# A change to a kernel

A Trainium2 kernel in Tile for eight cores. Each change is traced through the code before it is run; then its result is given, and at the end why.

## The inputs

From the reference program:

~~~python
kernel_name = 'mk_prb_d1_jaxref_r2_76ea37'
_drawn_inputs = setup_float32
def setup_float32(seed: int=0):
    np.random.seed(seed)
    _w = jnp.asarray
    def _L0_attn_setup():
        import jax, jax.numpy as jnp
        import numpy as np
        HEADS = 8
        KS = 4
        ST = 2
        key = jax.random.key(0)
        k1, k2, k3, k4 = jax.random.split(key, 4)
        B, L, C = (8, 1024, 512)
        s = C ** (-0.5)
        x = jax.random.normal(k1, (B, L, C), dtype=jnp.float32)
        w_qkv = jax.random.normal(k2, (C, 3 * C), dtype=jnp.float32) * s
        w_out = jax.random.normal(k3, (C, C), dtype=jnp.float32) * s
        b_out = jax.random.normal(k4, (C,), dtype=jnp.float32)
        return {'x': x, 'w_qkv': w_qkv, 'w_out': w_out, 'b_out': b_out}
    _L0_attn_in = _L0_attn_setup()
    def _L0_ffn_setup():
        import jax, jax.numpy as jnp
        import numpy as np
        BLOCK = 16
        _GRID = jnp.array([0.0, 0.5, 1.0, 1.5, 2.0, 3.0, 4.0, 6.0], dtype=jnp.float32)
        _MID = jnp.array([0.25, 0.75, 1.25, 1.75, 2.5, 3.5, 5.0], dtype=jnp.float32)
        def fp4_quant_dequant(x):
            shape = x.shape
            xb = x.reshape(shape[:-1] + (shape[-1] // BLOCK, BLOCK))
            scale = jnp.max(jnp.abs(xb), axis=-1, keepdims=True) / 6.0
            scale = jnp.maximum(scale, jnp.float32(1e-12))
            xn = xb / scale
            idx = jnp.searchsorted(_MID, jnp.abs(xn))
            q = _GRID[idx] * jnp.sign(xn) * scale
            return q.reshape(shape)
        def fp4_linear(x, w):
            xq = fp4_quant_dequant(x)
            wq = fp4_quant_dequant(w)
            return jnp.einsum('bsk,nk->bsn', xq, wq)
        key = jax.random.key(0)
        k1, k2, k3, k4 = jax.random.split(key, 4)
        H, I = (512, 1408)
        x = jax.random.normal(k1, (4, 2048, H), dtype=jnp.float32)
        w_gate = jax.random.normal(k2, (I, H), dtype=jnp.float32) * 0.02
        w_up = jax.random.normal(k3, (I, H), dtype=jnp.float32) * 0.02
        w_down = jax.random.normal(k4, (H, I), dtype=jnp.float32) * 0.02
        return {'x': x, 'w_gate': w_gate, 'w_up': w_up, 'w_down': w_down}
    _L0_ffn_in = _L0_ffn_setup()
    _d = {'L0_attn_x': _L0_attn_in['x'], 'L0_attn_w_qkv': _L0_attn_in['w_qkv'], 'L0_attn_w_out': _L0_attn_in['w_out'], 'L0_attn_b_out': _L0_attn_in['b_out'], 'L0_ffn_w_gate': _L0_ffn_in['w_gate'], 'L0_ffn_w_up': _L0_ffn_in['w_up'], 'L0_ffn_w_down': _L0_ffn_in['w_down']}
    _x0 = _d['L0_attn_x']
    _d['L0_attn_x'] = jax.random.normal(jax.random.fold_in(jax.random.key(0), 1), (8, 1024, 512), dtype=_x0.dtype)
    del _x0
    return _d
def setup_float32(seed=0):
    import zlib
    import numpy as np
    out = dict(_drawn_inputs(seed))
    spreads = {}
    factors = {}
    for name, (base, spread) in spreads.items():
        noise = np.random.default_rng([zlib.crc32(name.encode()), seed]).standard_normal(out[name].shape)
        drawn = base * np.exp(spread * noise) if base else spread * noise
        out[name] = jnp.asarray(drawn.astype(out[name].dtype))
    for name, factor in factors.items():
        out[name] = (out[name] * factor).astype(out[name].dtype)
    return out
def setup_inputs():
    return {k: jnp.asarray(v).astype(jnp.bfloat16) for k, v in setup_float32(0).items()}
~~~

## The kernel

This version passes the check below.

~~~python
import concourse.bass as bass
import concourse.tile as tile
from concourse import mybir
A = mybir.AluOpType
AF = mybir.ActivationFunctionType
AX = mybir.AxisListType
bf = mybir.dt.bfloat16
f32 = mybir.dt.float32
f16 = mybir.dt.float16
u16 = mybir.dt.uint16
_CORES = ("core_a", "core_b", "hbm")
SCALE = 512.0 ** -0.5
EPS = 1e-5
def input_shard_spec():
    return {
        "L0_attn_x": (_CORES, None, None),
        "L0_ffn_w_gate": (_CORES, None),
        "L0_ffn_w_up": (_CORES, None),
        "L0_ffn_w_down": (_CORES, None),
    }
def kernel(tc: tile.TileContext, ins: dict, outs: list) -> None:
    nc = tc.nc
    V, S, G, T = nc.vector, nc.scalar, nc.gpsimd, nc.tensor
    x = ins["L0_attn_x"].rearrange("b (t p) c -> p (b t) c", p=128)
    wqkv = ins["L0_attn_w_qkv"].rearrange("(k p) n -> p k n", p=128)
    wout = ins["L0_attn_w_out"].rearrange("(k p) n -> p k n", p=128)
    bout = ins["L0_attn_b_out"]
    wg, wu, wd = ins["L0_ffn_w_gate"], ins["L0_ffn_w_up"], ins["L0_ffn_w_down"]
    ov = outs[0].rearrange("b (t p) c -> p b t c", p=128)
    groups = [list(range(8))]
    with (
        tc.sbuf_pool(name="cst", bufs=1) as P,
        tc.sbuf_pool(name="wk", bufs=2) as WK,
        tc.psum_pool(name="ps", bufs=2) as PS,
    ):
        X = P.tile([128, 8, 512], bf, name="X")
        W = P.tile([128, 4, 1536], bf, name="W")
        WO = P.tile([128, 4, 512], bf, name="WO")
        WLQ = P.tile([128, 8192], bf, name="WLQ", tag="P64")
        WL, WQ = WLQ[:, 0:2240], WLQ[:, 2240:4480]
        y_w = WLQ[:, 4480:6720].bitcast(f16).rearrange("p (b e) -> p b e", e=16)
        bb = P.tile([128, 512], bf, name="bb")
        nc.sync.dma_start(out=X[:, 0, :], in_=x[:, 0, :])
        nc.sync.dma_start(out=WL[:, 0:512], in_=wg[0:128, :])
        nc.sync.dma_start(out=WL[0:48, 512:1024], in_=wg[128:176, :])
        nc.sync.dma_start(out=WL[48:128, 512:1024], in_=wu[0:80, :])
        nc.sync.dma_start(out=WL[0:96, 1024:1536], in_=wu[80:176, :])
        nc.sync.dma_start(out=WL[96:128, 1024:1536], in_=wu[0:32, :])
        nc.sync.dma_start(out=WL[0:64, 1536:2240], in_=wd[:, 0:704])
        nc.sync.dma_start(out=WL[64:128, 1536:2240], in_=wd[:, 704:1408])
        nc.sync.dma_start(out=X[:, 1, :], in_=x[:, 1, :])
        nc.sync.dma_start(out=W[:, :, 1024:1536], in_=wqkv[:, :, 1024:1536])
        for t in range(2, 8):
            nc.sync.dma_start(out=X[:, t, :], in_=x[:, t, :])
        nc.sync.dma_start(out=W[:, :, 0:1024], in_=wqkv[:, :, 0:1024])
        nc.sync.dma_start(out=bb[:], in_=bout[:].partition_broadcast(128))
        nc.sync.dma_start(out=WO[:], in_=wout)
        ident = P.tile([128, 128], bf, name="ident")
        G.memset(ident[:], 0.0)
        G.affine_select(out=ident[:], in_=ident[:], pattern=[[-1, 128]], compare_op=A.not_equal,
                        fill=1.0, base=0, channel_multiplier=1)
        eps = P.tile([128, 1], f32, name="eps")
        V.memset(eps[:], EPS)
        hot = P.tile([128, 32], f32, name="hot")
        G.memset(hot[:], 1.0)
        G.affine_select(out=hot[:], in_=hot[:], pattern=[[-4, 32]], compare_op=A.is_ge,
                        fill=0.0, base=0, channel_multiplier=1)
        G.affine_select(out=hot[:], in_=hot[:], pattern=[[4, 32]], compare_op=A.is_ge,
                        fill=0.0, base=3, channel_multiplier=-1)
        hot8 = P.tile([128, 8], f32, name="hot8")
        V.tensor_reduce(out=hot8[:], in_=hot[:].rearrange("p (c g) -> p g c", g=8), axis=AX.X, op=A.add)
        hot16 = P.tile([128, 16], f32, name="hot16")
        V.tensor_reduce(out=hot16[:], in_=hot[:].rearrange("p (c g) -> p g c", g=16), axis=AX.X, op=A.add)
        mneg = P.tile([128, 64, 8], bf, name="mneg")
        V.tensor_scalar(out=mneg[:], in0=hot8[:].unsqueeze(1).to_broadcast([128, 64, 8]),
                        scalar1=1.0, scalar2=1e30, op0=A.subtract, op1=A.mult)
        m01 = P.tile([128, 16, 4], bf, name="m01")
        V.tensor_copy(out=m01[:], in_=hot16[:].unsqueeze(2).to_broadcast([128, 16, 4]))
        r4 = P.tile([128, 4, 32], f32, name="r4")
        G.memset(r4[:], 0.0)
        G.affine_select(out=r4[:], in_=r4[:], pattern=[[-1, 4], [-4, 32]], compare_op=A.not_equal,
                        fill=1.0, base=0, channel_multiplier=1)
        res = P.tile([128, 4], f32, name="res")
        V.tensor_reduce(out=res[:], in_=r4[:], axis=AX.X, op=A.add)
        wide = P.tile([128, 136], bf, name="wide")
        G.memset(wide[:], 0.0)
        G.affine_select(out=wide[:], in_=wide[:], pattern=[[-1, 136]], compare_op=A.not_equal,
                        fill=1.0, base=4, channel_multiplier=1)
        sel = P.tile([128, 4, 136], bf, name="sel")
        for j in range(4):
            V.tensor_scalar(out=sel[:, j, :], in0=wide[:], scalar1=res[:, j:j + 1], scalar2=None, op0=A.mult)
        def quant(dst, src, nb, tag):
            am = WK.tile([128, nb], f32, name="am", tag="am" + tag, bufs=1 if tag == "w" else 2)
            V.tensor_reduce(out=am[:], in_=src.rearrange("p (b e) -> p b e", e=16), axis=AX.X,
                            op=A.max, apply_absolute_value=True)
            b1 = 1 if tag == "w" else 2
            ti = WK.tile([128, nb], f32, name="ti", tag="ti" + tag, bufs=b1)
            V.tensor_scalar(out=ti[:], in0=am[:], scalar1=2.0 ** 14 / 6.0, scalar2=2.0 ** 14 * 1e-12,
                            op0=A.mult, op1=A.max)
            iv = WK.tile([128, nb], f32, name="iv", tag="iv" + tag, bufs=b1)
            V.reciprocal(out=iv[:], in_=ti[:])
            y = y_w if tag == "w" else WK.tile([128, nb, 16], f16, name="y", tag="y" + tag, bufs=b1)
            V.tensor_tensor(out=y[:], in0=src.rearrange("p (b e) -> p b e", e=16),
                            in1=iv[:].unsqueeze(2).to_broadcast([128, nb, 16]), op=A.mult)
            yb = y[:].rearrange("p b e -> p (b e)").bitcast(u16)
            V.tensor_scalar(out=yb, in0=yb, scalar1=255, scalar2=None, op0=A.add)
            V.tensor_scalar(out=yb, in0=yb, scalar1=0xFE00, scalar2=None, op0=A.bitwise_and)
            G.tensor_tensor(out=dst.rearrange("p (b e) -> p b e", e=16), in0=y[:],
                            in1=ti[:].unsqueeze(2).to_broadcast([128, nb, 16]), op=A.mult)
        xnT = P.tile([128, 4, 1024], bf, name="xnT")
        xqT = P.tile([128, 4, 1024], bf, name="xqT")
        def layernorm(t):
            st = WK.tile([128, 6], f32, name="st")
            V.bn_stats(out=st[:], in_=X[:, t, :])
            mv = WK.tile([128, 2], f32, name="mv")
            V.bn_aggr(out=mv[:], in_=st[:])
            sd = WK.tile([128, 1], f32, name="sd")
            S.activation(out=sd[:], in_=mv[:, 1:2], func=AF.Sqrt, bias=eps[:], scale=1.0)
            rs = WK.tile([128, 1], f32, name="rs")
            V.reciprocal(out=rs[:], in_=sd[:])
            xn = WK.tile([128, 512], bf, name="xn", bufs=8)
            V.tensor_scalar(out=xn[:], in0=X[:, t, :], scalar1=mv[:, 0:1], scalar2=rs[:],
                            op0=A.subtract, op1=A.mult)
            tp = PS.tile([128, 8, 128], bf, name="tp")
            for k in range(4):
                T.transpose(tp[:, k, :], xn[:, 128 * k:128 * k + 128], ident[:])
            S.copy(out=xnT[:, :, 128 * t:128 * t + 128], in_=tp[:, 0:4, :])
            return xn
        def xquant(t, xn):
            xq = WK.tile([128, 512], bf, name="xq")
            quant(xq[:], xn[:], 32, "x")
            tp = PS.tile([128, 8, 128], bf, name="tp")
            for k in range(4):
                T.transpose(tp[:, k, :], xq[:, 128 * k:128 * k + 128], ident[:])
            S.copy(out=xqT[:, :, 128 * t:128 * t + 128], in_=tp[:, 0:4, :])
        xns = {0: layernorm(0)}
        quant(WQ, WL, 140, "w")
        GUs = P.tile([128, 4, 352], bf, name="GUs")
        WDs = P.tile([128, 11, 64], bf, name="WDs")
        GU = P.tile([128, 8, 4, 352], bf, name="GU")
        WD = P.tile([128, 8, 11, 64], bf, name="WD")
        for rt in range(3):
            n = 128 if rt < 2 else 96
            tp = PS.tile([128, 8, 128], bf, name="tp")
            for k in range(4):
                T.transpose(tp[:, k, :], WQ[:, 512 * rt + 128 * k:512 * rt + 128 * k + 128], ident[:])
            V.tensor_copy(out=GUs[:, :, 128 * rt:128 * rt + n], in_=tp[:, 0:4, 0:n])
        tp = PS.tile([128, 8, 128], bf, name="tp")
        for m in range(5):
            T.transpose(tp[:, m, :], WQ[:, 1536 + 128 * m:1664 + 128 * m], ident[:])
        for hh in range(2):
            T.transpose(tp[64 * hh:64 * hh + 64, 5, 0:64], WQ[64 * hh:64 * hh + 64, 2176:2240],
                        ident[64 * hh:64 * hh + 64, 64 * hh:64 * hh + 64])
        V.tensor_copy(out=WDs[:, 0:10, :].rearrange("p (h m) f -> p h m f", h=2),
                      in_=tp[:, 0:5, :].rearrange("p m (h f) -> p h m f", h=2))
        V.tensor_copy(out=WDs[:, 10, :], in_=tp[:, 5, 0:64])
        for dst, src, pat in ((GU, GUs, "R p k f -> S p R k f"), (WD, WDs, "R p k f -> S p R k f")):
            with tc.collective(replica_groups=groups, shared_outs=[dst[:]], sems=1) as cc:
                inc = cc.remote_dma_broadcast_einops(dst[:], src[:], remote_sem=cc.sems[0], repeat=pat)
                cc.wait_inc(cc.sems[0], inc, acquire=[dst[:]])
        xb = P.tile([128, 8, 512], f32, name="xb")
        cnt = P.tile([128, 3], f32, name="cnt")
        G.memset(cnt[:], 2.0)
        G.memset(cnt[0:2, 0:1], 1.0)
        G.affine_select(out=cnt[:, 2:3], in_=cnt[:, 2:3], pattern=[[0, 1]], compare_op=A.is_ge,
                        fill=1.0, base=125, channel_multiplier=-1)
        bc = P.tile([128, 3, 512], bf, name="bc")
        for c in range(3):
            G.tensor_scalar(out=bc[:, c, :], in0=bb[:], scalar1=cnt[:, c:c + 1], scalar2=1.0,
                            op0=A.mult, op1=A.mult)
        for t in range(8):
            c = 0 if t == 0 else 2 if t == 7 else 1
            G.tensor_tensor(out=xb[:, t, :], in0=X[:, t, :], in1=bc[:, c, :], op=A.add)
        QK = P.tile([128, 2, 4, 1032], bf, name="QK", tag="QK")
        VE = P.tile([128, 8, 512], bf, name="VE")
        VO = P.tile([128, 8, 512], bf, name="VO")
        G.memset(QK[:, :, :, 1024:1032], 0.0)
        G.memset(VO[96:128, 7, :], 0.0)
        for t in range(1, 8):
            xns[t] = layernorm(t)
        for u in range(4):
            pr = PS.tile([128, 2, 512], f32, name="pr")
            for a in range(2):
                t = 2 * u + a
                for k in range(4):
                    T.matmul(pr[:, a, :], lhsT=xnT[:, k, 128 * t:128 * t + 128], rhs=W[:, k, 1024:1536],
                             start=k == 0, stop=k == 3)
            S.copy(out=VE[:, 2 * u:2 * u + 2, :], in_=pr[:])
        nc.sync.dma_start(out=VO[0:126, :, :], in_=VE[2:128, :, :])
        nc.sync.dma_start(out=VO[126:128, 0:7, :], in_=VE[0:2, 1:8, :])
        for hf in range(2):
            for hp in range(4):
                pr = PS.tile([128, 2, 512], f32, name="pr")
                for a in range(2):
                    for k in range(4):
                        T.matmul(pr[:, a, :], lhsT=W[:, k, 512 * a + 128 * hp:512 * a + 128 * hp + 128],
                                 rhs=xnT[:, k, 512 * hf:512 * hf + 512], start=k == 0, stop=k == 3)
                S.copy(out=QK[:, :, hp, 512 * hf:512 * hf + 512], in_=pr[:])
        for t in range(8):
            xquant(t, xns[t])
        oT = P.tile([128, 4, 1024], bf, name="oT")
        P64 = P.tile([128, 2, 64, 16, 4], bf, name="P64", tag="P64")
        for hf in range(2):
            Sc = WK.tile([128, 64, 4], f32, name="Sc")
            for ps in range(2):
                pr = PS.tile([128, 2, 512], f32, name="pr")
                for hb in range(2):
                    T.matmul(pr[:, hb, :], lhsT=ident[:], rhs=mneg[:].rearrange("p a b -> p (a b)"),
                             start=True, stop=False, skip_group_check=True)
                for tl in range(4):
                    for hp in range(4):
                        for hb in range(2):
                            for b in range(4):
                                t0 = 512 * hf + 128 * tl + 32 * b + 2 * ps
                                c0 = (tl * 4 + hp) * 32
                                T.matmul(
                                    pr[32 * b:32 * b + 32, hb, c0:c0 + 32].rearrange("p (i g) -> p i g", i=4),
                                    lhsT=QK[64 * hb:64 * hb + 64, 0, hp, t0:t0 + 32],
                                    rhs=QK[64 * hb:64 * hb + 64, 1, hp, t0:t0 + 32].rearrange("p (g i) -> p i g", i=4),
                                    start=False, stop=True, skip_group_check=True)
                V.tensor_reduce(out=Sc[:, 32 * ps:32 * ps + 32, :].rearrange("p t i -> p (t i)"),
                                in_=pr[:].rearrange("p h (n g) -> p (h n) g", g=8), axis=AX.X, op=A.max)
            mx = WK.tile([128, 64], f32, name="mx")
            V.tensor_reduce(out=mx[:], in_=Sc[:], axis=AX.X, op=A.max)
            V.tensor_tensor(out=Sc[:], in0=Sc[:], in1=mx[:].unsqueeze(2).to_broadcast([128, 64, 4]), op=A.subtract)
            Ex = WK.tile([128, 64, 4], f32, name="Ex")
            S.activation(out=Ex[:], in_=Sc[:], func=AF.Exp, scale=SCALE)
            sm = WK.tile([128, 64], f32, name="sm")
            V.tensor_reduce(out=sm[:], in_=Ex[:], axis=AX.X, op=A.add)
            V.reciprocal(out=sm[:], in_=sm[:])
            Pc = WK.tile([128, 4, 64], bf, name="Pc")
            V.tensor_tensor(out=Pc[:].rearrange("p i t -> p t i"), in0=Ex[:],
                            in1=sm[:].unsqueeze(2).to_broadcast([128, 64, 4]), op=A.mult)
            pt = PS.tile([128, 512], f32, name="acc")
            ptv = pt[:, 0:256].rearrange("p (t j) -> p t j", j=4)
            for j in range(4):
                for i in range(4):
                    o = 4 - (i - j)
                    T.matmul(ptv[:, :, j], lhsT=sel[:, j, o:o + 128], rhs=Pc[:, i, :],
                             start=i == 0, stop=i == 3)
            PTb = WK.tile([128, 64, 4], bf, name="PTb")
            V.tensor_copy(out=PTb[:], in_=ptv)
            V.tensor_tensor(out=P64[:, hf, :, :, :],
                            in0=PTb[:].unsqueeze(2).to_broadcast([128, 64, 16, 4]),
                            in1=m01[:].unsqueeze(1).to_broadcast([128, 64, 16, 4]), op=A.mult)
        for ps in range(2):
            vt = VE if ps == 0 else VO
            for tp2 in range(4):
                pr = PS.tile([128, 2, 512], f32, name="pr")
                for tl2 in range(2):
                    t = 2 * tp2 + tl2
                    hf, tl = t // 4, t % 4
                    for hp in range(4):
                        for hb in range(2):
                            for r in range(2):
                                c0 = (tl2 * 4 + hp) * 64
                                ti = ((ps * 2 + hb) * 4 + tl) * 4 + hp
                                T.matmul(pr[64 * hb:64 * hb + 64, r, c0:c0 + 64],
                                         lhsT=vt[64 * r:64 * r + 64, t, 128 * hp + 64 * hb:128 * hp + 64 * hb + 64],
                                         rhs=P64[64 * r:64 * r + 64, hf, ti, :, :].rearrange("p g j -> p (g j)"),
                                         start=True, stop=True, skip_group_check=True)
                for tl2 in range(2):
                    t = 2 * tp2 + tl2
                    src = pr[:, :, 256 * tl2:256 * tl2 + 256].rearrange("p r (h q) -> p h r q", h=4)
                    if ps == 0:
                        S.copy(out=oT[:, :, 128 * t:128 * t + 128].rearrange("p h (r q) -> p h r q", r=2), in_=src)
                    elif t < 7:
                        d = oT[:, :, 128 * t + 2:128 * t + 130].rearrange("p h (r q) -> p h r q", r=2)
                        V.tensor_tensor(out=d, in0=src, in1=d, op=A.add)
                    else:
                        for r, n in ((0, 64), (1, 60)):
                            d = oT[:, :, 898 + 64 * r:898 + 64 * r + n]
                            V.tensor_tensor(out=d, in0=src[:, :, r, 0:n], in1=d, op=A.add)
        EV = P.tile([128, 2, 8, 512], bf, name="EV", tag="QK")
        for t in range(8):
            tok = slice(128 * t, 128 * t + 128)
            h = WK.tile([128, 1408], bf, name="h")
            for c in range(4):
                pr = PS.tile([128, 2, 512], f32, name="pr")
                for k in range(4):
                    for a in range(2):
                        T.matmul(pr[:, a, 0:352].rearrange("p (r f) -> p r f", r=2),
                                 lhsT=xqT[:, k, tok], rhs=GU[:, 2 * c:2 * c + 2, k, 176 * a:176 * a + 176],
                                 start=k == 0, stop=k == 3)
                s = WK.tile([128, 352], bf, name="s")
                S.activation(out=s[:], in_=pr[:, 0, 0:352], func=AF.Silu)
                V.tensor_tensor(out=h[:, 352 * c:352 * c + 352], in0=pr[:, 1, 0:352], in1=s[:], op=A.mult)
            hq = h
            quant(hq[:], h[:], 88, "h")
            hT = WK.tile([128, 11, 128], bf, name="hT")
            hq2 = hq[:].rearrange("p (h f) -> p h f", h=2)
            for part in (range(0, 6), range(6, 11)):
                tp = PS.tile([128, 8, 128], bf, name="tp")
                for n, ch in enumerate(part):
                    if ch < 10:
                        T.transpose(tp[:, n, :], hq2[:, ch // 5, 128 * (ch % 5):128 * (ch % 5) + 128], ident[:])
                    else:
                        for hh in range(2):
                            T.transpose(tp[64 * hh:64 * hh + 64, n, :], hq2[:, hh, 640:704], ident[:])
                if part[0] == 0:
                    V.tensor_copy(out=hT[:, 0:6, :], in_=tp[:, 0:6, :])
                else:
                    S.copy(out=hT[:, 6:11, :], in_=tp[:, 0:5, :])
            acc = PS.tile([128, 512], f32, name="acc")
            for hp in range(4):
                T.matmul(acc[:], lhsT=oT[:, hp, tok], rhs=WO[:, hp, :], start=hp == 0, stop=False)
            for ch in range(11):
                T.matmul(acc[:].rearrange("p (r f) -> p r f", r=8), lhsT=hT[:, ch, :], rhs=WD[:, :, ch, :],
                         start=False, stop=ch == 10)
            ot = WK.tile([128, 512], bf, name="ot")
            V.tensor_tensor(out=ot[:], in0=acc[:], in1=xb[:, t, :], op=A.add)
            ev = EV[:, t % 2, :, :]
            with tc.collective(replica_groups=groups, shared_outs=[ev], sems=1) as cc:
                inc = cc.remote_dma_broadcast_einops(ev, ot[:], remote_sem=cc.sems[0], repeat="R p f -> S p R f")
                cc.wait_inc(cc.sems[0], inc, acquire=[ev])
            nc.sync.dma_start(out=ov[:, :, t, :], in_=ev)
~~~

## The check

Each version is built for the chip and then run in the instruction-level simulator with its race detector on. The run must end, and the outputs must be finite and agree with the reference within bounds. A version can fail by a data race, a semaphore race, a deadlock, NaN or inf, wrong values, a read of memory that it has not written, or a refusal by the build. The simulator fills memory that was never written with NaN and refuses most reads of bytes that still belong to an earlier tile. Tile gives a tile its slot at its first write; tiles of one tag take their slots in the order in which the code first writes them, while other ready work may be reordered; a deadlock over slots is found when the kernel is built. The race detector takes semaphore waits and drains, with what follows from them, as order. Queue order serves between TensorE's matmuls and transposes, except in the row-tile case below; on another engine it does not order a compute instruction's write after an earlier compute instruction's read, whatever the distance. It also counts as data races, when nothing orders them, two engines on one PSUM bank and 32-partition quadrant, reads included; two matmuls from different row tiles of one tiling mode into one bank and quadrant; and two Pool instructions in which different Q7 cores both read or both write the same 16 partitions, the cores being counted from each operand's start partition. A wait on an engine's compute instruction covers its earlier compute instructions. Most reads of SBUF or PSUM bytes last written under another tensor's name are refused, padding included.

## Change 1, to the kernel above

~~~diff
--- before.py
+++ after.py
@@ -38,29 +38,27 @@
         WO = P.tile([128, 4, 512], bf, name="WO")
         WLQ = P.tile([128, 8192], bf, name="WLQ", tag="P64")
         WL, WQ = WLQ[:, 0:2240], WLQ[:, 2240:4480]
-        y_w = WLQ[:, 4480:6720].bitcast(f16).rearrange("p (b e) -> p b e", e=16)
+        y_w = WLQ[:, 4480:6720].bitcast(f16)
         bb = P.tile([128, 512], bf, name="bb")
-        nc.sync.dma_start(out=X[:, 0, :], in_=x[:, 0, :])
+        for t in range(3):
+            nc.sync.dma_start(out=X[:, t, :], in_=x[:, t, :])
+        nc.sync.dma_start(out=W[:, :, 1024:1536], in_=wqkv[:, :, 1024:1536])
+        for t in range(3, 8):
+            nc.sync.dma_start(out=X[:, t, :], in_=x[:, t, :])
         nc.sync.dma_start(out=WL[:, 0:512], in_=wg[0:128, :])
         nc.sync.dma_start(out=WL[0:48, 512:1024], in_=wg[128:176, :])
         nc.sync.dma_start(out=WL[48:128, 512:1024], in_=wu[0:80, :])
         nc.sync.dma_start(out=WL[0:96, 1024:1536], in_=wu[80:176, :])
         nc.sync.dma_start(out=WL[96:128, 1024:1536], in_=wu[0:32, :])
+        nc.sync.dma_start(out=W[:, :, 0:1024], in_=wqkv[:, :, 0:1024])
         nc.sync.dma_start(out=WL[0:64, 1536:2240], in_=wd[:, 0:704])
         nc.sync.dma_start(out=WL[64:128, 1536:2240], in_=wd[:, 704:1408])
-        nc.sync.dma_start(out=X[:, 1, :], in_=x[:, 1, :])
-        nc.sync.dma_start(out=W[:, :, 1024:1536], in_=wqkv[:, :, 1024:1536])
-        for t in range(2, 8):
-            nc.sync.dma_start(out=X[:, t, :], in_=x[:, t, :])
-        nc.sync.dma_start(out=W[:, :, 0:1024], in_=wqkv[:, :, 0:1024])
         nc.sync.dma_start(out=bb[:], in_=bout[:].partition_broadcast(128))
         nc.sync.dma_start(out=WO[:], in_=wout)
         ident = P.tile([128, 128], bf, name="ident")
         G.memset(ident[:], 0.0)
         G.affine_select(out=ident[:], in_=ident[:], pattern=[[-1, 128]], compare_op=A.not_equal,
                         fill=1.0, base=0, channel_multiplier=1)
-        eps = P.tile([128, 1], f32, name="eps")
-        V.memset(eps[:], EPS)
         hot = P.tile([128, 32], f32, name="hot")
         G.memset(hot[:], 1.0)
         G.affine_select(out=hot[:], in_=hot[:], pattern=[[-4, 32]], compare_op=A.is_ge,
@@ -89,96 +87,52 @@
         sel = P.tile([128, 4, 136], bf, name="sel")
         for j in range(4):
             V.tensor_scalar(out=sel[:, j, :], in0=wide[:], scalar1=res[:, j:j + 1], scalar2=None, op0=A.mult)
-        def quant(dst, src, nb, tag):
-            am = WK.tile([128, nb], f32, name="am", tag="am" + tag, bufs=1 if tag == "w" else 2)
+        def quant(dst, src, y, nb, tag):
+            b1 = 1 if tag == "w" else 2
+            am = WK.tile([128, nb], f32, name="am", tag="am" + tag, bufs=b1)
             V.tensor_reduce(out=am[:], in_=src.rearrange("p (b e) -> p b e", e=16), axis=AX.X,
                             op=A.max, apply_absolute_value=True)
-            b1 = 1 if tag == "w" else 2
             ti = WK.tile([128, nb], f32, name="ti", tag="ti" + tag, bufs=b1)
             V.tensor_scalar(out=ti[:], in0=am[:], scalar1=2.0 ** 14 / 6.0, scalar2=2.0 ** 14 * 1e-12,
                             op0=A.mult, op1=A.max)
             iv = WK.tile([128, nb], f32, name="iv", tag="iv" + tag, bufs=b1)
             V.reciprocal(out=iv[:], in_=ti[:])
-            y = y_w if tag == "w" else WK.tile([128, nb, 16], f16, name="y", tag="y" + tag, bufs=b1)
-            V.tensor_tensor(out=y[:], in0=src.rearrange("p (b e) -> p b e", e=16),
+            V.tensor_tensor(out=y.rearrange("p (b e) -> p b e", e=16), in0=src.rearrange("p (b e) -> p b e", e=16),
                             in1=iv[:].unsqueeze(2).to_broadcast([128, nb, 16]), op=A.mult)
-            yb = y[:].rearrange("p b e -> p (b e)").bitcast(u16)
+            yb = y.bitcast(u16)
             V.tensor_scalar(out=yb, in0=yb, scalar1=255, scalar2=None, op0=A.add)
             V.tensor_scalar(out=yb, in0=yb, scalar1=0xFE00, scalar2=None, op0=A.bitwise_and)
-            G.tensor_tensor(out=dst.rearrange("p (b e) -> p b e", e=16), in0=y[:],
+            G.tensor_tensor(out=dst.rearrange("p (b e) -> p b e", e=16), in0=y.rearrange("p (b e) -> p b e", e=16),
                             in1=ti[:].unsqueeze(2).to_broadcast([128, nb, 16]), op=A.mult)
         xnT = P.tile([128, 4, 1024], bf, name="xnT")
         xqT = P.tile([128, 4, 1024], bf, name="xqT")
-        def layernorm(t):
-            st = WK.tile([128, 6], f32, name="st")
-            V.bn_stats(out=st[:], in_=X[:, t, :])
-            mv = WK.tile([128, 2], f32, name="mv")
-            V.bn_aggr(out=mv[:], in_=st[:])
-            sd = WK.tile([128, 1], f32, name="sd")
-            S.activation(out=sd[:], in_=mv[:, 1:2], func=AF.Sqrt, bias=eps[:], scale=1.0)
-            rs = WK.tile([128, 1], f32, name="rs")
-            V.reciprocal(out=rs[:], in_=sd[:])
-            xn = WK.tile([128, 512], bf, name="xn", bufs=8)
-            V.tensor_scalar(out=xn[:], in0=X[:, t, :], scalar1=mv[:, 0:1], scalar2=rs[:],
-                            op0=A.subtract, op1=A.mult)
-            tp = PS.tile([128, 8, 128], bf, name="tp")
-            for k in range(4):
-                T.transpose(tp[:, k, :], xn[:, 128 * k:128 * k + 128], ident[:])
-            S.copy(out=xnT[:, :, 128 * t:128 * t + 128], in_=tp[:, 0:4, :])
-            return xn
-        def xquant(t, xn):
-            xq = WK.tile([128, 512], bf, name="xq")
-            quant(xq[:], xn[:], 32, "x")
-            tp = PS.tile([128, 8, 128], bf, name="tp")
-            for k in range(4):
-                T.transpose(tp[:, k, :], xq[:, 128 * k:128 * k + 128], ident[:])
-            S.copy(out=xqT[:, :, 128 * t:128 * t + 128], in_=tp[:, 0:4, :])
-        xns = {0: layernorm(0)}
-        quant(WQ, WL, 140, "w")
-        GUs = P.tile([128, 4, 352], bf, name="GUs")
-        WDs = P.tile([128, 11, 64], bf, name="WDs")
-        GU = P.tile([128, 8, 4, 352], bf, name="GU")
-        WD = P.tile([128, 8, 11, 64], bf, name="WD")
-        for rt in range(3):
-            n = 128 if rt < 2 else 96
-            tp = PS.tile([128, 8, 128], bf, name="tp")
-            for k in range(4):
-                T.transpose(tp[:, k, :], WQ[:, 512 * rt + 128 * k:512 * rt + 128 * k + 128], ident[:])
-            V.tensor_copy(out=GUs[:, :, 128 * rt:128 * rt + n], in_=tp[:, 0:4, 0:n])
-        tp = PS.tile([128, 8, 128], bf, name="tp")
-        for m in range(5):
-            T.transpose(tp[:, m, :], WQ[:, 1536 + 128 * m:1664 + 128 * m], ident[:])
-        for hh in range(2):
-            T.transpose(tp[64 * hh:64 * hh + 64, 5, 0:64], WQ[64 * hh:64 * hh + 64, 2176:2240],
-                        ident[64 * hh:64 * hh + 64, 64 * hh:64 * hh + 64])
-        V.tensor_copy(out=WDs[:, 0:10, :].rearrange("p (h m) f -> p h m f", h=2),
-                      in_=tp[:, 0:5, :].rearrange("p m (h f) -> p h m f", h=2))
-        V.tensor_copy(out=WDs[:, 10, :], in_=tp[:, 5, 0:64])
-        for dst, src, pat in ((GU, GUs, "R p k f -> S p R k f"), (WD, WDs, "R p k f -> S p R k f")):
-            with tc.collective(replica_groups=groups, shared_outs=[dst[:]], sems=1) as cc:
-                inc = cc.remote_dma_broadcast_einops(dst[:], src[:], remote_sem=cc.sems[0], repeat=pat)
-                cc.wait_inc(cc.sems[0], inc, acquire=[dst[:]])
-        xb = P.tile([128, 8, 512], f32, name="xb")
-        cnt = P.tile([128, 3], f32, name="cnt")
-        G.memset(cnt[:], 2.0)
-        G.memset(cnt[0:2, 0:1], 1.0)
-        G.affine_select(out=cnt[:, 2:3], in_=cnt[:, 2:3], pattern=[[0, 1]], compare_op=A.is_ge,
-                        fill=1.0, base=125, channel_multiplier=-1)
-        bc = P.tile([128, 3, 512], bf, name="bc")
-        for c in range(3):
-            G.tensor_scalar(out=bc[:, c, :], in0=bb[:], scalar1=cnt[:, c:c + 1], scalar2=1.0,
-                            op0=A.mult, op1=A.mult)
-        for t in range(8):
-            c = 0 if t == 0 else 2 if t == 7 else 1
-            G.tensor_tensor(out=xb[:, t, :], in0=X[:, t, :], in1=bc[:, c, :], op=A.add)
         QK = P.tile([128, 2, 4, 1032], bf, name="QK", tag="QK")
         VE = P.tile([128, 8, 512], bf, name="VE")
         VO = P.tile([128, 8, 512], bf, name="VO")
         G.memset(QK[:, :, :, 1024:1032], 0.0)
         G.memset(VO[96:128, 7, :], 0.0)
-        for t in range(1, 8):
-            xns[t] = layernorm(t)
-        for u in range(4):
+        GUs = P.tile([128, 4, 352], bf, name="GUs")
+        WDs = P.tile([128, 11, 64], bf, name="WDs")
+        GU = P.tile([128, 8, 4, 352], bf, name="GU")
+        WD = P.tile([128, 8, 11, 64], bf, name="WD")
+        oT = P.tile([128, 4, 1024], bf, name="oT")
+        xns, xqs, hs, pts = {}, {}, {}, {}
+        def ln(t):
+            st = WK.tile([128, 6], f32, name="st")
+            V.bn_stats(out=st[:], in_=X[:, t, :])
+            mv = WK.tile([128, 2], f32, name="mv")
+            V.bn_aggr(out=mv[:], in_=st[:])
+            rs = WK.tile([128, 1], f32, name="rs")
+            G.tensor_scalar(out=rs[:], in0=mv[:, 1:2], scalar1=EPS, scalar2=-0.5, op0=A.add, op1=A.pow)
+            xns[t] = WK.tile([128, 512], bf, name="xn", bufs=8)
+            V.tensor_scalar(out=xns[t][:], in0=X[:, t, :], scalar1=mv[:, 0:1], scalar2=rs[:],
+                            op0=A.subtract, op1=A.mult)
+        def tx(src, dst, t):
+            tp = PS.tile([128, 8, 128], bf, name="tp")
+            for k in range(4):
+                T.transpose(tp[:, k, :], src[:, 128 * k:128 * k + 128], ident[:])
+            S.copy(out=dst[:, :, 128 * t:128 * t + 128], in_=tp[:, 0:4, :])
+        def vmm(u):
             pr = PS.tile([128, 2, 512], f32, name="pr")
             for a in range(2):
                 t = 2 * u + a
@@ -186,22 +140,56 @@
                     T.matmul(pr[:, a, :], lhsT=xnT[:, k, 128 * t:128 * t + 128], rhs=W[:, k, 1024:1536],
                              start=k == 0, stop=k == 3)
             S.copy(out=VE[:, 2 * u:2 * u + 2, :], in_=pr[:])
-        nc.sync.dma_start(out=VO[0:126, :, :], in_=VE[2:128, :, :])
-        nc.sync.dma_start(out=VO[126:128, 0:7, :], in_=VE[0:2, 1:8, :])
-        for hf in range(2):
-            for hp in range(4):
-                pr = PS.tile([128, 2, 512], f32, name="pr")
-                for a in range(2):
-                    for k in range(4):
-                        T.matmul(pr[:, a, :], lhsT=W[:, k, 512 * a + 128 * hp:512 * a + 128 * hp + 128],
-                                 rhs=xnT[:, k, 512 * hf:512 * hf + 512], start=k == 0, stop=k == 3)
-                S.copy(out=QK[:, :, hp, 512 * hf:512 * hf + 512], in_=pr[:])
-        for t in range(8):
-            xquant(t, xns[t])
-        oT = P.tile([128, 4, 1024], bf, name="oT")
-        P64 = P.tile([128, 2, 64, 16, 4], bf, name="P64", tag="P64")
-        for hf in range(2):
-            Sc = WK.tile([128, 64, 4], f32, name="Sc")
+        def qkmm(hf, hp):
+            pr = PS.tile([128, 2, 512], f32, name="pr")
+            for a in range(2):
+                for k in range(4):
+                    T.matmul(pr[:, a, :], lhsT=W[:, k, 512 * a + 128 * hp:512 * a + 128 * hp + 128],
+                             rhs=xnT[:, k, 512 * hf:512 * hf + 512], start=k == 0, stop=k == 3)
+            S.copy(out=QK[:, :, hp, 512 * hf:512 * hf + 512], in_=pr[:])
+        def gather(dst, src):
+            with tc.collective(replica_groups=groups, shared_outs=[dst], sems=1) as cc:
+                inc = cc.remote_dma_broadcast_einops(dst, src, remote_sem=cc.sems[0], repeat="R p k f -> S p R k f")
+                cc.wait_inc(cc.sems[0], inc, acquire=[dst])
+        def wt_gu():
+            for rt in range(3):
+                n = 128 if rt < 2 else 96
+                tp = PS.tile([128, 8, 128], bf, name="tp")
+                for k in range(4):
+                    T.transpose(tp[:, k, :], WQ[:, 512 * rt + 128 * k:512 * rt + 128 * k + 128], ident[:])
+                S.copy(out=GUs[:, :, 128 * rt:128 * rt + n], in_=tp[:, 0:4, 0:n])
+            gather(GU[:], GUs[:])
+        def wt_d():
+            tp = PS.tile([128, 8, 128], bf, name="tp")
+            for m in range(5):
+                T.transpose(tp[:, m, :], WQ[:, 1536 + 128 * m:1664 + 128 * m], ident[:])
+            for hh in range(2):
+                T.transpose(tp[64 * hh:64 * hh + 64, 5, 0:64], WQ[64 * hh:64 * hh + 64, 2176:2240],
+                            ident[64 * hh:64 * hh + 64, 64 * hh:64 * hh + 64])
+            S.copy(out=WDs[:, 0:10, :].rearrange("p (h m) f -> p h m f", h=2),
+                   in_=tp[:, 0:5, :].rearrange("p m (h f) -> p h m f", h=2))
+            S.copy(out=WDs[:, 10, :], in_=tp[:, 5, 0:64])
+            gather(WD[:], WDs[:])
+        def xquant(t):
+            xqs[t] = WK.tile([128, 512], bf, name="xq", bufs=3)
+            y = WK.tile([128, 512], f16, name="y", tag="yx", bufs=3)
+            quant(xqs[t][:], xns[t][:], y[:], 32, "x")
+        def xb_all():
+            cnt = P.tile([128, 3], f32, name="cnt")
+            G.memset(cnt[:], 2.0)
+            G.memset(cnt[0:2, 0:1], 1.0)
+            G.affine_select(out=cnt[:, 2:3], in_=cnt[:, 2:3], pattern=[[0, 1]], compare_op=A.is_ge,
+                            fill=1.0, base=125, channel_multiplier=-1)
+            bc = P.tile([128, 3, 512], bf, name="bc")
+            for c in range(3):
+                G.tensor_scalar(out=bc[:, c, :], in0=bb[:], scalar1=cnt[:, c:c + 1], scalar2=1.0,
+                                op0=A.mult, op1=A.mult)
+            for t in range(8):
+                c = 0 if t == 0 else 2 if t == 7 else 1
+                G.tensor_tensor(out=xb[:, t, :], in0=X[:, t, :], in1=bc[:, c, :], op=A.add)
+        Scs, Pcs = {}, {}
+        def scores(hf):
+            Scs[hf] = WK.tile([128, 64, 4], f32, name="Sc")
             for ps in range(2):
                 pr = PS.tile([128, 2, 512], f32, name="pr")
                 for hb in range(2):
@@ -218,19 +206,25 @@
                                     lhsT=QK[64 * hb:64 * hb + 64, 0, hp, t0:t0 + 32],
                                     rhs=QK[64 * hb:64 * hb + 64, 1, hp, t0:t0 + 32].rearrange("p (g i) -> p i g", i=4),
                                     start=False, stop=True, skip_group_check=True)
-                V.tensor_reduce(out=Sc[:, 32 * ps:32 * ps + 32, :].rearrange("p t i -> p (t i)"),
+                V.tensor_reduce(out=Scs[hf][:, 32 * ps:32 * ps + 32, :].rearrange("p t i -> p (t i)"),
                                 in_=pr[:].rearrange("p h (n g) -> p (h n) g", g=8), axis=AX.X, op=A.max)
+        def softmax(hf):
+            Sc = Scs[hf]
             mx = WK.tile([128, 64], f32, name="mx")
             V.tensor_reduce(out=mx[:], in_=Sc[:], axis=AX.X, op=A.max)
             V.tensor_tensor(out=Sc[:], in0=Sc[:], in1=mx[:].unsqueeze(2).to_broadcast([128, 64, 4]), op=A.subtract)
             Ex = WK.tile([128, 64, 4], f32, name="Ex")
             S.activation(out=Ex[:], in_=Sc[:], func=AF.Exp, scale=SCALE)
+            return Ex
+        def softmax2(hf, Ex):
             sm = WK.tile([128, 64], f32, name="sm")
             V.tensor_reduce(out=sm[:], in_=Ex[:], axis=AX.X, op=A.add)
             V.reciprocal(out=sm[:], in_=sm[:])
-            Pc = WK.tile([128, 4, 64], bf, name="Pc")
-            V.tensor_tensor(out=Pc[:].rearrange("p i t -> p t i"), in0=Ex[:],
+            Pcs[hf] = WK.tile([128, 4, 64], bf, name="Pc")
+            V.tensor_tensor(out=Pcs[hf][:].rearrange("p i t -> p t i"), in0=Ex[:],
                             in1=sm[:].unsqueeze(2).to_broadcast([128, 64, 4]), op=A.mult)
+        def expand(hf):
+            Pc = Pcs[hf]
             pt = PS.tile([128, 512], f32, name="acc")
             ptv = pt[:, 0:256].rearrange("p (t j) -> p t j", j=4)
             for j in range(4):
@@ -239,54 +233,56 @@
                     T.matmul(ptv[:, :, j], lhsT=sel[:, j, o:o + 128], rhs=Pc[:, i, :],
                              start=i == 0, stop=i == 3)
             PTb = WK.tile([128, 64, 4], bf, name="PTb")
-            V.tensor_copy(out=PTb[:], in_=ptv)
+            S.copy(out=PTb[:], in_=ptv)
             V.tensor_tensor(out=P64[:, hf, :, :, :],
                             in0=PTb[:].unsqueeze(2).to_broadcast([128, 64, 16, 4]),
                             in1=m01[:].unsqueeze(1).to_broadcast([128, 64, 16, 4]), op=A.mult)
-        for ps in range(2):
+        def av(ps, tp2):
             vt = VE if ps == 0 else VO
-            for tp2 in range(4):
-                pr = PS.tile([128, 2, 512], f32, name="pr")
-                for tl2 in range(2):
-                    t = 2 * tp2 + tl2
-                    hf, tl = t // 4, t % 4
-                    for hp in range(4):
-                        for hb in range(2):
-                            for r in range(2):
-                                c0 = (tl2 * 4 + hp) * 64
-                                ti = ((ps * 2 + hb) * 4 + tl) * 4 + hp
-                                T.matmul(pr[64 * hb:64 * hb + 64, r, c0:c0 + 64],
-                                         lhsT=vt[64 * r:64 * r + 64, t, 128 * hp + 64 * hb:128 * hp + 64 * hb + 64],
-                                         rhs=P64[64 * r:64 * r + 64, hf, ti, :, :].rearrange("p g j -> p (g j)"),
-                                         start=True, stop=True, skip_group_check=True)
-                for tl2 in range(2):
-                    t = 2 * tp2 + tl2
-                    src = pr[:, :, 256 * tl2:256 * tl2 + 256].rearrange("p r (h q) -> p h r q", h=4)
-                    if ps == 0:
-                        S.copy(out=oT[:, :, 128 * t:128 * t + 128].rearrange("p h (r q) -> p h r q", r=2), in_=src)
-                    elif t < 7:
-                        d = oT[:, :, 128 * t + 2:128 * t + 130].rearrange("p h (r q) -> p h r q", r=2)
-                        V.tensor_tensor(out=d, in0=src, in1=d, op=A.add)
-                    else:
-                        for r, n in ((0, 64), (1, 60)):
-                            d = oT[:, :, 898 + 64 * r:898 + 64 * r + n]
-                            V.tensor_tensor(out=d, in0=src[:, :, r, 0:n], in1=d, op=A.add)
-        EV = P.tile([128, 2, 8, 512], bf, name="EV", tag="QK")
-        for t in range(8):
+            pr = PS.tile([128, 2, 512], f32, name="pr")
+            for tl2 in range(2):
+                t = 2 * tp2 + tl2
+                hf, tl = t // 4, t % 4
+                for hp in range(4):
+                    for hb in range(2):
+                        for r in range(2):
+                            c0 = (tl2 * 4 + hp) * 64
+                            ti = ((ps * 2 + hb) * 4 + tl) * 4 + hp
+                            T.matmul(pr[64 * hb:64 * hb + 64, r, c0:c0 + 64],
+                                     lhsT=vt[64 * r:64 * r + 64, t, 128 * hp + 64 * hb:128 * hp + 64 * hb + 64],
+                                     rhs=P64[64 * r:64 * r + 64, hf, ti, :, :].rearrange("p g j -> p (g j)"),
+                                     start=True, stop=True, skip_group_check=True)
+            for tl2 in range(2):
+                t = 2 * tp2 + tl2
+                src = pr[:, :, 256 * tl2:256 * tl2 + 256].rearrange("p r (h q) -> p h r q", h=4)
+                if ps == 0:
+                    S.copy(out=oT[:, :, 128 * t:128 * t + 128].rearrange("p h (r q) -> p h r q", r=2), in_=src)
+                elif t < 7:
+                    d = oT[:, :, 128 * t + 2:128 * t + 130].rearrange("p h (r q) -> p h r q", r=2)
+                    V.tensor_tensor(out=d, in0=src, in1=d, op=A.add)
+                else:
+                    for r, n in ((0, 64), (1, 60)):
+                        d = oT[:, :, 898 + 64 * r:898 + 64 * r + n]
+                        V.tensor_tensor(out=d, in0=src[:, :, r, 0:n], in1=d, op=A.add)
+        def gu(t, c):
             tok = slice(128 * t, 128 * t + 128)
-            h = WK.tile([128, 1408], bf, name="h")
-            for c in range(4):
-                pr = PS.tile([128, 2, 512], f32, name="pr")
-                for k in range(4):
-                    for a in range(2):
-                        T.matmul(pr[:, a, 0:352].rearrange("p (r f) -> p r f", r=2),
-                                 lhsT=xqT[:, k, tok], rhs=GU[:, 2 * c:2 * c + 2, k, 176 * a:176 * a + 176],
-                                 start=k == 0, stop=k == 3)
-                s = WK.tile([128, 352], bf, name="s")
-                S.activation(out=s[:], in_=pr[:, 0, 0:352], func=AF.Silu)
-                V.tensor_tensor(out=h[:, 352 * c:352 * c + 352], in0=pr[:, 1, 0:352], in1=s[:], op=A.mult)
-            hq = h
-            quant(hq[:], h[:], 88, "h")
+            if c == 0:
+                hs[t] = WK.tile([128, 1408], bf, name="h", bufs=3)
+            pr = PS.tile([128, 2, 512], f32, name="pr")
+            for k in range(4):
+                for a in range(2):
+                    T.matmul(pr[:, a, 0:352].rearrange("p (r f) -> p r f", r=2),
+                             lhsT=xqT[:, k, tok], rhs=GU[:, 2 * c:2 * c + 2, k, 176 * a:176 * a + 176],
+                             start=k == 0, stop=k == 3)
+            s = WK.tile([128, 352], bf, name="s")
+            S.activation(out=s[:], in_=pr[:, 0, 0:352], func=AF.Silu)
+            V.tensor_tensor(out=hs[t][:, 352 * c:352 * c + 352], in0=pr[:, 1, 0:352], in1=s[:], op=A.mult)
+        def hquant(t):
+            y = WK.tile([128, 1408], f16, name="y", tag="yh")
+            quant(hs[t][:], hs[t][:], y[:], 88, "h")
+        def down(t):
+            tok = slice(128 * t, 128 * t + 128)
+            hq = hs[t]
             hT = WK.tile([128, 11, 128], bf, name="hT")
             hq2 = hq[:].rearrange("p (h f) -> p h f", h=2)
             for part in (range(0, 6), range(6, 11)):
@@ -297,20 +293,88 @@
                     else:
                         for hh in range(2):
                             T.transpose(tp[64 * hh:64 * hh + 64, n, :], hq2[:, hh, 640:704], ident[:])
-                if part[0] == 0:
-                    V.tensor_copy(out=hT[:, 0:6, :], in_=tp[:, 0:6, :])
-                else:
-                    S.copy(out=hT[:, 6:11, :], in_=tp[:, 0:5, :])
-            acc = PS.tile([128, 512], f32, name="acc")
-            for hp in range(4):
-                T.matmul(acc[:], lhsT=oT[:, hp, tok], rhs=WO[:, hp, :], start=hp == 0, stop=False)
-            for ch in range(11):
-                T.matmul(acc[:].rearrange("p (r f) -> p r f", r=8), lhsT=hT[:, ch, :], rhs=WD[:, :, ch, :],
-                         start=False, stop=ch == 10)
+                S.copy(out=hT[:, part[0]:part[-1] + 1, :], in_=tp[:, 0:len(part), :])
+            nh = 2 if t == 7 else 1
+            n = 512 // nh
             ot = WK.tile([128, 512], bf, name="ot")
-            V.tensor_tensor(out=ot[:], in0=acc[:], in1=xb[:, t, :], op=A.add)
-            ev = EV[:, t % 2, :, :]
-            with tc.collective(replica_groups=groups, shared_outs=[ev], sems=1) as cc:
-                inc = cc.remote_dma_broadcast_einops(ev, ot[:], remote_sem=cc.sems[0], repeat="R p f -> S p R f")
-                cc.wait_inc(cc.sems[0], inc, acquire=[ev])
-            nc.sync.dma_start(out=ov[:, :, t, :], in_=ev)
+            for q in range(nh):
+                cs = slice(n * q, n * q + n)
+                acc = PS.tile([128, 512], f32, name="acc")
+                for hp in range(4):
+                    T.matmul(acc[:, 0:n], lhsT=oT[:, hp, tok], rhs=WO[:, hp, cs], start=hp == 0, stop=False)
+                for ch in range(11):
+                    T.matmul(acc[:, 0:n].rearrange("p (r f) -> p r f", f=64), lhsT=hT[:, ch, :],
+                             rhs=WD[:, n // 64 * q:n // 64 * q + n // 64, ch, :], start=False, stop=ch == 10)
+                V.tensor_tensor(out=ot[:, cs], in0=acc[:, 0:n], in1=xb[:, t, cs], op=A.add)
+                ev = EV[:, t % 2, :, cs]
+                with tc.collective(replica_groups=groups, shared_outs=[ev], sems=1) as cc:
+                    inc = cc.remote_dma_broadcast_einops(ev, ot[:, cs], remote_sem=cc.sems[0],
+                                                         repeat="R p f -> S p R f")
+                    cc.wait_inc(cc.sems[0], inc, acquire=[ev])
+                nc.sync.dma_start(out=ov[:, :, t, cs], in_=ev)
+        E = mybir.EngineType
+        with tc.manual_schedule(engines={E.PE, E.Activation, E.DVE, E.Pool, E.SP}):
+            for t in range(8):
+                ln(t)
+                tx(xns[t], xnT, t)
+                if t == 3:
+                    vmm(0)
+                if t >= 5:
+                    vmm(t - 4)
+            nc.sync.dma_start(out=VO[0:126, :, :], in_=VE[2:128, :, :])
+            nc.sync.dma_start(out=VO[126:128, 0:7, :], in_=VE[0:2, 1:8, :])
+            qkmm(0, 0)
+            quant(WQ[:, 0:1536], WL[:, 0:1536], y_w[:, 0:1536], 96, "w")
+            qkmm(0, 1)
+            wt_gu()
+            quant(WQ[:, 1536:2240], WL[:, 1536:2240], y_w[:, 1536:2240], 44, "v")
+            xquant(0)
+            xquant(1)
+            qkmm(0, 2)
+            wt_d()
+            qkmm(0, 3)
+            tx(xqs[0], xqT, 0)
+            xquant(2)
+            qkmm(1, 0)
+            tx(xqs[1], xqT, 1)
+            xquant(3)
+            qkmm(1, 1)
+            qkmm(1, 2)
+            tx(xqs[2], xqT, 2)
+            qkmm(1, 3)
+            tx(xqs[3], xqT, 3)
+            xb = P.tile([128, 8, 512], f32, name="xb")
+            P64 = P.tile([128, 2, 64, 16, 4], bf, name="P64", tag="P64")
+            scores(0)
+            scores(1)
+            e0 = softmax(0)
+            e1 = softmax(1)
+            gu(0, 0)
+            softmax2(0, e0)
+            gu(0, 1)
+            softmax2(1, e1)
+            expand(0)
+            gu(0, 2)
+            expand(1)
+            gu(0, 3)
+            hquant(0)
+            for c in range(4):
+                gu(1, c)
+            for tp2 in range(4):
+                av(0, tp2)
+                av(1, tp2)
+            hquant(1)
+            xquant(4)
+            tx(xqs[4], xqT, 4)
+            xb_all()
+            EV = P.tile([128, 2, 8, 512], bf, name="EV", tag="QK")
+            for t in range(2, 8):
+                for c in range(4):
+                    gu(t, c)
+                hquant(t)
+                if t < 5:
+                    xquant(t + 3)
+                    tx(xqs[t + 3], xqT, t + 3)
+                down(t - 2)
+            down(6)
+            down(7)
~~~

### Trace

1. The hunks, in order.
 - `y_w` becomes a flat [128, 2240] f16 view. The input DMAs on `nc.sync` are reordered. `eps` is dropped.
 - `quant` takes `y` as an argument, with tags `am/ti/iv` + w, v, x, h.
 - `layernorm` becomes `ln`, using `G.tensor_scalar(... op0=A.add, op1=A.pow)`, and `tx`.
 - QK, VE, VO, GUs, WDs, GU, WD and oT are created earlier. The weight quantisation is split 96 + 44 blocks.
 - Several PSUM evacuations move from Vector to Scalar.
 - `xq` and `yx` get 3 buffers, and `h` gets 3.
 - `down` splits t = 7 into two halves of 256 columns, with a collective for each.
 - All phases are issued inside `tc.manual_schedule` over five engines.

2. Inputs. Are all of the bytes of WL still written? Columns 0:512 come from wg; 512:1024 from rows 0:48 and 48:128; 1024:1536 from 0:96 and 96:128; 1536:2240 from 0:64 and 64:128. X gets t = 0..2 and 3..7; W gets 1024:1536 and 0:1024. Every destination is still written once. `eps` had one reader, the Sqrt, which is also gone.

3. `quant` views. The w call takes `WL[:, 0:1536]` with nb = 96, and 96·16 = 1536. The v call takes 1536:2240 with nb = 44, and 44·16 = 704. Together that is 140 blocks. `y_w` occupies WLQ columns 4480:6720, disjoint from WQ at 2240:4480. x passes 512 = 32·16 and h passes 1408 = 88·16. `y.bitcast(u16)` keeps a 2-byte width, so shapes hold, and the arithmetic is unchanged.

4. `ln`. `mv[:, 1:2]` is variance; adding 1e-5 and raising to −0.5 equals the old reciprocal of the square root. Operands are SBUF, so Pool's lack of a PSUM port is not touched. The Trainium skill does not say whether Pool takes `pow`; no printed line refuses it, and a small doubt stays. Ordering: mv is written by Vector and read by Pool, and rs is written by Pool and read by Vector. Each is a tile dependency across engines, for which semaphores are generated. `mv` and `rs` have two slots; at t = 2 the `bn_aggr` write into slot 0 waits for Pool's read from t = 0 through the slot release. All these Pool operands start at partition 0, so each Q7 core keeps its own 16 partitions.

5. V and QK phases. `vmm(0)` at t = 3 reads xnT for t = 0, 1; t = 5 gives `vmm(1)` (t = 2, 3); t = 7 gives `vmm(3)` (6, 7), after `tx(xns[7], ...)`. VE is therefore complete before the two VO DMAs. The last row group, VO[126:128, 7], still has the memset, issued earlier. Could `scores(0)` read an unwritten QK column? Its largest t0 is 384 + 96 + 2 = 482, ending at 514, inside half 1. All eight `qkmm` calls precede `scores(0)`. For hf = 1 the end is 1026, within the zeroed 1024:1032.

6. Slots in a fixed order: does any first write need a release that is issued later?
 - xn: eight tiles, eight slots.
 - xq: tile 3 takes tile 0's slot, and `tx(xqs[0], ...)` stands before `xquant(3)`. Tile 4 needs tx 1, tile 5 tx 2, tile 7 tx 4; all are earlier.
 - h: tile 3 in `gu(3, 0)` needs `down(0)`, issued at the end of t = 2. Tile 4 needs `down(1)`, at the end of t = 3. Tile 7 needs `down(4)`, at the end of t = 6.
 - Sc, Ex, sm, Pc: two tiles, two slots.
 - P64 shares WLQ's slot, first written in `expand(0)`, after `wt_gu`, `wt_d` and both quants.
 - EV takes QK's slot, first written in `down(0)`, after `scores(1)`.
 - acc: two from `expand`, both read by `S.copy` before `down(0)`.
 Every release lies earlier in written order, so no cycle forms.

7. xqT readers. `gu(0)` and `gu(1)` follow tx 0..3. `gu(4, ·)` needs tx 4, issued before the loop. `gu(5)` needs tx 5 from t = 2, and `gu(7)` needs tx 7 from t = 4. No column is read unwritten. The closures name `xb`, `P64` and `EV`, all assigned before the first call that uses them; `xb_all` writes xb before `down(0)` reads it.

8. PSUM. tp is 2 KiB × 2, pr 4 KiB × 2, acc 2 KiB × 2: 2 + 4 + 2 = 8 banks, as available. In `scores` hb chooses both the row tile and the bank; in `av` r does the same. Different row tiles therefore do not meet in a bank. The 64-row transposes go to partitions 64hh, different quadrants. In `wt_d` both reads of tp are now Scalar, after the transposes by dependency. In `expand` the four j groups run to completion one at a time. `start=True` clears bits and keeps data, as the Trainium skill's PSUM page states, so finished columns survive.

9. SBUF, per partition. Constants pool: X 8192, W 12288, WO 4096, WLQ 16384, bb 1024, small constants about 3552 padded, xnT and xqT 16384, GUs 2816, WDs 1408, GU 22528, WD 11264, xb 16384, cnt 32, bc 3072, QK 16512, VE, VO and oT 24576: 160512. Work pool: w 1152, v 1152, x 768, yx 3072, h statistics 2112, yh 5632, st/mv/rs 192, xn 8192, xq 3072, Sc 2048, mx 512, Ex 2048, sm 512, Pc 1024, PTb 1024, h 8448, s 1408, hT 5632, ot 2048: 50048. The total is 210560, against about 208 KiB, which is the usable size on the Trainium skill's SBUF page. It fits, with about 2,300 bytes to spare.

10. The split at t = 7. With n = 256, q = 1: `acc[:, 0:256]` viewed as 4 × 64, `WD[:, 4:8, ch, :]`, WO columns 256:512, xb the same, ov the same. For other t, n = 512 and WD[:, 0:8]. Could a collective overwrite an ev half still being stored? `shared_outs=[ev]` makes the earlier `ov` DMA, t = 5, a reader that must finish first; the two halves are disjoint bytes. Each core issues the same collectives in the same order, and no send depends on a later instruction of a peer, so the fixed order does not hang.

11. Forecast. Nothing above becomes a failure. The riskiest new access is the reuse of three `h` slots under the fixed order, closed by `down(t - 2)` ending each trip. Remaining doubts are the Pool `pow` and the thin SBUF margin. A pass is the expected result.

Verdict before the run: it passes the check (chance of passing: 77 in 100).

### Result

The version was refused by the build.

~~~text
AssertionError: tensor_scalar on nc.gpsimd: op0=add and op1=pow must each be one of bypass, add, subtract, mult, max, min, is_equal, is_gt, is_ge, is_le, is_lt, the Pool engine's TENSOR_SCALAR op set (neuron-cc: NCC_IXCG966 "Instruction engine check failed (Pool)"; a bit-vector op pair is a Vector-engine-only form there, NCC_IBIR766). not_equal and the bit-vector ops run on nc.vector.tensor_scalar; divide, pow, mod and abs_max on neither engine's tensor_scalar
~~~

## Trying a fix

The message refuses a `tensor_scalar` on `nc.gpsimd` with op0=add and op1=pow. Add is in the listed Pool set; pow is not. The only such call is in `ln`: `G.tensor_scalar(out=rs[:], in0=mv[:, 1:2], scalar1=EPS, scalar2=-0.5, op0=A.add, op1=A.pow)`, which the change put in place of the Sqrt and the reciprocal. Step 4 left this very point as a small doubt. The other Pool `tensor_scalar`, in `xb_all`, uses mult twice and is allowed. A repair has to give 1/sqrt(variance + EPS) without pow in a `tensor_scalar`. Moving the line to Vector would not do, since the message bars pow from both engines' `tensor_scalar`. The Sqrt on Scalar with bias `eps[:]`, followed by `V.reciprocal`, is the form that passed before, so only those lines and the `eps` tile return.

~~~diff
--- before.py
+++ after.py
@@ -60,4 +60,6 @@
         G.affine_select(out=ident[:], in_=ident[:], pattern=[[-1, 128]], compare_op=A.not_equal,
                         fill=1.0, base=0, channel_multiplier=1)
+        eps = P.tile([128, 1], f32, name="eps")
+        V.memset(eps[:], EPS)
         hot = P.tile([128, 32], f32, name="hot")
         G.memset(hot[:], 1.0)
@@ -123,6 +125,8 @@
             mv = WK.tile([128, 2], f32, name="mv")
             V.bn_aggr(out=mv[:], in_=st[:])
+            sd = WK.tile([128, 1], f32, name="sd")
+            S.activation(out=sd[:], in_=mv[:, 1:2], func=AF.Sqrt, bias=eps[:], scale=1.0)
             rs = WK.tile([128, 1], f32, name="rs")
-            G.tensor_scalar(out=rs[:], in0=mv[:, 1:2], scalar1=EPS, scalar2=-0.5, op0=A.add, op1=A.pow)
+            V.reciprocal(out=rs[:], in_=sd[:])
             xns[t] = WK.tile([128, 512], bf, name="xn", bufs=8)
             V.tensor_scalar(out=xns[t][:], in0=X[:, t, :], scalar1=mv[:, 0:1], scalar2=rs[:],
~~~

No pow is left, and both calls stood in the passing kernel. In the fixed order, `eps` is written before the block and each Sqrt stands before the `S.copy` of its own `tx`, so no wait cycle arises. Padded to 32 bytes, `eps` adds 32 and two `sd` slots add 64: 96 bytes against the trace's about 2,300 spare. The remaining risk is a second fault, hidden because the build stopped here, in the manual schedule, the space total or the split collectives. Chance of passing: 77 in 100.

The patched version read memory that it had not written, or went out of bounds.

~~~text
concourse.bass_interp.WorkerFailure: Worker process crashed during simulation: 1 (exit code 1), 2 (exit code 1), 3 (exit code 1), 4 (exit code 1), 5 (exit code 1), 6 (exit code 1), 7 (exit code 1), 8 (exit code 1)
Worker 1 raised RuntimeError: Attempt to read data for sbuf tensor oT_174 (id: 31) accessed memory that's partially uninitialized
(The other workers' errors are in this exception's `raised`, and on stderr.)
~~~

### A second try, on top of the first

The refused pow is gone: this version builds, and the simulator now stops all eight workers. The new fault was hidden behind the build error. Worker 1 reports a read of `oT` that is partially uninitialized. In `av`, ps = 1 with t < 7 reads and adds into `oT[:, :, 128 * t + 2:128 * t + 130]`, whose last two columns belong to t + 1. The loop of the change calls `av(0, tp2)` and then `av(1, tp2)`. At tp2 = 0 the first writes columns 0:256, while t = 1 in the second reads 130:258, so 256 and 257 are unwritten; tp2 = 1 and 2 repeat it at 512 and 768. Before the change every ps = 0 copy came first. A repair has to write the next pair before the shifted add; delaying `av(1, ...)` by one pair does so and keeps the interleaving.

~~~diff
--- before.py
+++ after.py
@@ -367,5 +367,7 @@
             for tp2 in range(4):
                 av(0, tp2)
-                av(1, tp2)
+                if tp2 > 0:
+                    av(1, tp2 - 1)
+            av(1, 3)
             hquant(1)
             xquant(4)
~~~

Now `av(1, 0)` reads up to column 257 after `av(0, 1)` has written 256:512, and pairs 1 and 2 follow alike. `av(1, 3)` ends at column 1021, inside what `av(0, 3)` wrote. The copies also no longer overwrite sums. All eight calls remain, each emptying its `pr` tile in the same call, so the two slots form no cycle, and no space is added. What is left is a later fault in the feed-forward loop or the split collective. Chance of passing: 85 in 100.

The patched version passed the check.

The run confirms both patches together: the square root without `pow`, and `av(1, ...)` one pair late. They cure both faults for the check; the patched version was not run on a chip. Given up are the Pool form of the root, which returns to Scalar and Vector, and the direct pairing of `av(0, tp2)` with `av(1, tp2)`. The order of the two `av` passes stays interleaved, and no further place needs mending.

## Why change 1 failed

Two rules decide. The build's message gives the first: both ops of a Pool `tensor_scalar` have to be in its op set, and Vector's form does not take `pow` either. Before the change, Scalar's Sqrt and `V.reciprocal` kept `ln`'s value clear of that rule.

The second is the check's rule on memory not yet written. Tile orders accesses to the same bytes in the order in which the code states them; it does not move a read behind a write of those bytes that the code places later. The ps = 1 pass is shifted by two columns and adds in place, so each pair but the last also needs the first two columns of the next pair. Two full passes, ps = 0 and then ps = 1, had supplied them. In the paired loop those columns would be wrong even if the read were let through, because the next ps = 0 copy overwrites the sum and its share is lost.

On a chip. The build refuses this version, so no program exists and nothing reaches a chip.

The trace in hindsight. Step 4 went wrong. It closed on "no printed line refuses it, and a small doubt stays", which treats the absence of a printed refusal as permission. The printed code gave a warning, not a proof: every other Pool `tensor_scalar` used `A.mult`, `A.mult`, and no instruction of the passing kernel used `pow`.

The second fault has no step of its own. Step 5 tests QK's columns and step 7 xqT's for reads before writes, but `oT` is not put to that test, although the change reorders the `av` calls. The slice `128 * t + 2:128 * t + 130` in the printed code was enough to find it.

Step 11 carries both on: "Nothing above becomes a failure" is false because of step 4's `pow`, and the forecast of a pass also fails on the `oT` read. Its remaining doubts omit `oT`, and it names the three `h` slots as the riskiest new access, where the early `oT` read is the one that fails. Step 9's sums hold: 160512 and 50048 give 210560, which leaves about 2,300 bytes. The patched version adds `eps` and `sd` to that and still fits.

To carry over. When a change moves arithmetic to a Pool `tensor_scalar`, check each of `op0` and `op1` against that engine's op set; `pow` is refused there and, by the message, on Vector's `tensor_scalar` too. When it interleaves two passes over one buffer, check that each in-place read, shifted edges included, comes after the write it needs, and that no later plain write of the other pass overwrites the result.
